# A change to a kernel

A Trainium2 kernel in raw Bass. Each change is traced through the code before it is run; then its result is given, and at the end why.

## The inputs

The reference program's inputs, by name, type and shape:

~~~text
L0_attn_x: float32 [1, 4096, 512]
L0_attn_w_qkv: float32 [1536, 512]
L0_attn_w_out: float32 [512, 512]
L0_attn_w_c1: float32 [128, 512]
L0_attn_w_c2: float32 [1, 128]
L0_ffn_w_gate: int8 [512, 2048]
L0_ffn_w_up: int8 [512, 2048]
L0_ffn_w_down: int8 [2048, 512]
L0_ffn_s_gate: float32 [2048]
L0_ffn_s_up: float32 [2048]
L0_ffn_s_down: float32 [512]
~~~

## The kernel

This version passes the check below. Parts that the changes do not touch are left out, as marked.

~~~python
from contextlib import ExitStack
import concourse.bass as bass
from concourse import mybir
F32 = mybir.dt.float32
F16 = mybir.dt.float16
BF16 = mybir.dt.bfloat16
I32 = mybir.dt.int32
ALU = mybir.AluOpType
ACT = mybir.ActivationFunctionType
AX = mybir.AxisListType
P = 128
EMB = 512
HEADS = 16
HEAD_DIM = EMB // HEADS
HALF = HEAD_DIM // 2
WINDOW = 64
REACH = WINDOW + 32
INTER = 2048
EPS = 1e-5
SCALE = float(HEAD_DIM) ** -0.5
KC = EMB // P
TILE = 512
NB = TILE // P
HG = 4
NG = HEADS // HG
STEPS = NB * NG
X1_SCALE = 2.0 ** 10
PROB_BITS = 14
MASKED = -(2.0 ** 120)
EXPONENT_BITS = 0x7F800000
assert STEPS == INTER // P and WINDOW * 2 == P
def done(kind, instruction, steps=1):
    instruction.then_inc(kind[0], steps)
# ... lines 34 to 39 left out
def free_view(ap, dims, offset=0):
    return bass.AP(ap.tensor, ap.offset + offset, [list(ap.ap[0])] + [list(d) for d in dims])
def build(nc, x, xT, w_qkvT, w_outT, w_gate, w_up, w_down, s_gate, s_up, s_down, rope, mask_mid, mask_first, unit,
# ... lines 43 to 45 left out
    S = x.shape[0]
    NT = S // TILE
    ctx = ExitStack()
    with ctx:
        def sb(name, shape, dt):
            return ctx.enter_context(nc.sbuf_tensor(name, shape, dt))
        def sem(name):
            return ctx.enter_context(nc.semaphore(name))
# ... lines 54 to 104 left out
        def turned_block(z, j):
            return keysT[:, :, j + 1, :] if z else qkT[:, j, :, :]
        x_rows = qkT[:, 0:2, :, :].rearrange("p s h c -> p (s h c)").bitcast(F32).rearrange("p (b n) -> p b n", b=NB)
        fuse32 = fuse[:, :, :, :].rearrange("p s a t -> p (s a t)").bitcast(F32)
        ROPE_AT, SPLIT_AT = 8, (4, 12)
# ... lines 110 to 116 left out
        def halves(rows):
            return rows.bitcast(F16).rearrange("p (z h c) -> p z h c", z=2, h=HG)
# ... lines 119 to 122 left out
        FIRST_SPLIT = len(first_split)
# ... lines 124 to 126 left out
        FIRST_TURNED = len(first_probsT)
# ... lines 128 to 131 left out
        bank = [ctx.enter_context(nc.psum_tensor(f"bank{i}", [P, 512], F32)) for i in range(8)]
        bank32 = [b[:, :] for b in bank]
        S_BANKS, O_BANK = (4, 6, 5), 7
        FIRST_S_BANKS = (4, 1, 0)
        QK_BANKS = ((0, 1), (2, 3), (4, 7), (6, 5))
        FIRST_QK_BANKS = ((2, 3), (0, 1), (5, 6), (2, 3))
        FIRST_V_BANKS = (7, 1, 0, 3)
        FIRST_PROJ_BANKS = (2, 4, 6, 5)
        DOWN_BANKS = (5, 7)
        FIRST_PARTS = (2, 2, 1, 1)
        LAST_HALVES = (slice(0, 3 * EMB // 4), slice(3 * EMB // 4, EMB))
        STORED_HALVES = (slice(0, EMB // 2), slice(EMB // 2, EMB))
        LAST_BANKS = (6, 7)
        kept_v_weights = nc.dram_tensor("kept_v_weights", (P, NB - 1, HEADS * HEAD_DIM), F32, kind="Internal").ap()
        def ev(name, per_tile):
            return sem(name), per_tile
# ... lines 148 to 239 left out
        SETUP_MAXIMA = 2 * KC + NB + 2
# ... lines 241 to 243 left out
        V_SETUP_STEPS = 9
# ... lines 245 to 261 left out
        def wait_x1T(eng, f, half):
            wait(x1T_in[half], eng, f, 31)
# ... lines 264 to 269 left out
        def qk_banks(j, ffn):
            even, odd = (QK_BANKS if ffn else FIRST_QK_BANKS)[j]
            return bank32[even], bank32[odd]
        def pair_banks(i):
            return qk_banks(2 * i, True) + qk_banks(2 * i + 1, True)
# ... lines 275 to 278 left out
        def kept_products(i):
            return rope_other if i == 0 else [o_rows[:, n, :] for n in range(NB)]
        def turn_of(i):
            return i - 1
        def x_sums(i):
            flat = (ffn_tmp[:, :, :].rearrange("p a n -> p (a n)"), probs[:, :, :, :].rearrange("p a h c -> p (a h c)"))[i]
            return flat.rearrange("p (s k t) -> p s k t", s=4, k=KC // 2)
# ... lines 286 to 293 left out
        HALF_EMB = EMB // 2
        SWAPPED = 4 * P
# ... lines 296 to 299 left out
        def added_v_weights(n):
            return v_cross[:, 1 + n, :, :, :].rearrange("p h z d -> p (h z d)").bitcast(F32)                .rearrange("p (k t) -> p k t", k=KC // 2)
        def v_places(i):
            front, back = bank32[2 * i], bank32[2 * i + 1]
            return front[:, 0:HALF_EMB], front[:, HALF_EMB:], back[:, 0:HALF_EMB], back[:, HALF_EMB:]
        V_FIRST, V_FIFTH, V_SIXTH, V_THIRD, V_SEVENTH, V_SECOND, V_FOURTH = range(7)
# ... lines 306 to 318 left out
        def added_out(n):
            home = (wg, wu)[n // 2]
            return home[:, n % 2 * (KC // 2):(n % 2 + 1) * (KC // 2), 0:SWAPPED].bitcast(F32)
        def o_places(i):
            return tuple(bank32[b][:, 0:HALF_EMB] for b in ((0, 1, 4, 6), (2, 3, 4, 6))[i])
# ... lines 324 to 328 left out
        def o_kept_rows(i):
            first, second, third, fourth = o_kept_products(i)
            return (free_view(first, [[2 * HALF_EMB, 2], [1, HALF_EMB]]), free_view(third, [[HALF_EMB, 2], [1, HALF_EMB]]))
        SUM_BACK_RIGHT = (0, 0)
        SUM_FRONT_LEFT = (1, 4)
        SUM_SECOND = (2, 1)
        SUM_THIRD = (3, 3)
        SUM_FOURTH = (4, 2)
        SUM_BACK = (5, 5)
        SUM_BACK_LEFT = (6, 6)
        SUM_FRONT = (7, 7)
        def wait_o_sum(eng, a, i, place):
            wait(o_summed, eng, a - 1, 8 * i + place[i])
        O_FIRST, O_SEVENTH, O_SECOND, O_SIXTH, O_FIFTH, O_FOURTH = range(6)
        def v_bank(j):
            return bank32[FIRST_V_BANKS[j]]
        def proj_bank(j):
            return bank32[FIRST_PROJ_BANKS[j]]
        def s_bank(s, ffn):
            return bank32[S_BANKS[s % 3] if ffn or s >= 3 else FIRST_S_BANKS[s]]
        def split_place(s, ffn):
            return xT_slots[s % 2] if ffn else first_split[s % FIRST_SPLIT]
        def probsT_place(s, ffn):
            return (xT_slots[2:] + y_slots)[s % 4] if ffn else first_probsT[s % FIRST_TURNED]
# ... lines 353 to 357 left out
        def wait_v_cross(eng, a, j):
            wait(v_cross_in[j], eng, a, 31)
# ... lines 360 to 363 left out
        def rows_place(ffn):
            return x_rows if ffn else x1
# ... lines 366 to 499 left out
            def body(t, attn, ffn, more, first_x1=False):
                a, f = t, t - 1
                if attn:
                    turn_qk(a, 0)
                    if first_x1:
                        for j in range(NB):
                            turn_x1(f, j)
                    for j in range(1, NB - 1):
                        turn_qk(a, j)
                    for j in range(2):
                        cross_v(a, j)
                    for s in range(STEPS):
                        turn_probs(a, s, ffn)
                        if s < 2:
                            cross_v(a, NB - 2 + s)
                        if s in (3, 5):
                            turn_qk(a, NB - 1, (s // 2 - 1,))
                        if s in (6, 8, 10, 12):
                            load_rows(a, s // 2 - 3)
                    if more:
                        for j in range(NB):
                            load_xT(a + 1, j)
                        load_tables(a + 1)
                    wait(proj_done, sp, a, NB - 1)
                    sp.sem_inc(passed, 1)
                    for j in range(NB):
                        turn_x1(a, j)
# ... lines 527 to 697 left out
            def body(t, attn, ffn, more, loads=False):
                a, f = t, t - 1
                if attn:
                    for j in range(1, NB):
                        split_low(a, j, ffn)
                for s in range(STEPS):
                    if attn and s:
                        split_probs(a, s - 1, ffn)
                    if s:
                        split_fuse(f, s - 1)
                    if attn and 5 <= s < 9:
                        add_out_weights(a, f, s - 5)
                    if attn and 11 <= s < 15:
                        add_front_o(a, f, s - 11)
                    if loads and s in (6, 8, 10, 12):
                        if s == 6:
                            wait(qk_low, pool, 0, NB - 1)
                            pool.sem_inc(passed, 1)
                            wait(pv_done, pool, 0, STEPS - 1)
                        part = slice((s // 2 - 3) * STEPS // 4, (s // 2 - 2) * STEPS // 4)
                        pool.dma_start(wd[:, part, :], w_down.rearrange("(s p) n -> p s n", p=P)[:, part, :])\
                            .then_inc(wd_in, 16)
                if attn:
                    split_probs(a, STEPS - 1, ffn)
                split_fuse(f, STEPS - 1)
                if attn:
                    for j in range(NB):
                        invert_deviation1(a, j)
                        if j == 1:
                            reload_columns(a)
                for j in range(NB):
                    i = 2 + j % 2
                    wait(ln2_chain, pool, f, 4 * j + 3)
                    done(rstd2, pool.tensor_tensor(rstd[:, i:i + 1], mean_var[:, i, 1:2], half_power[:, :], ALU.pow))
                    if attn and j >= 2:
                        for kept in range(2 * j - 4, 2 * j - 2):
                            keep_x1(a, kept, ffn)
                if more:
                    split_low(a + 1, 0, ffn)
# ... lines 737 to 749 left out
            def quarter(dst, lhsT, rhs, onto=False):
                return product(dst, [(lhsT[:, k, :], rhs[:, k, :]) for k in range(KC // 2)], onto)
# ... lines 752 to 793 left out
            def pair_sixth(a, i):
                wait(products_kept, pe, a - 1, 4 * turn_of(i))
                done(sixth_product, quarter(pair_banks(i)[2], x_sums(i)[:, 2, :, :], w_sums[:, 1, :, :], True))
            def pair_seventh(a, i):
                wait(products_kept, pe, a - 1, 4 * turn_of(i) + 2)
                done(seventh_product, quarter(pair_banks(i)[2], x_sums(i)[:, 0, :, :], w_sums[:, 2, :, :], True))
# ... lines 800 to 837 left out
            def values_seventh(a, i):
                wait(v_products_kept[i], pe, a - 1, 2)
                done(v_product[i], quarter(v_places(i)[3], x_sums(i)[:, 0, :, :], added_v_weights(1), True))
# ... lines 841 to 946 left out
                def quarter(dst, lhsT, rhs):
                    return product(dst, [(lhsT[:, k, :], rhs[:, k, :]) for k in range(KC // 2)])
# ... lines 949 to 1063 left out
            def body(t, attn, ffn, more):
                a, f = t, t - 1
                if attn:
                    project_values(a)
                for s in range(STEPS):
                    gate_bank, up_bank = bank32[2 * (s % 2)], bank32[2 * (s % 2) + 1]
                    rows = slice(0, TILE)
                    if s == 0 and not attn:
                        wait(columns_in, pe, f - 1, 31)
                        wait(proj_read, pe, f, 1)
                        wait_x1T(pe, f, 0)
                        rows = slice(TILE // 2, TILE)
                        inner(wg, s, gate_bank, slice(0, TILE // 2))
                    if s == 0:
                        pe.wait_ge(wffn_in, 2 * 16)
                        for half in range(2):
                            wait_x1T(pe, f, half)
                    if s == 0:
                        wait(columns_in, pe, f - 1, 31)
                    if s >= 2:
                        wait(gated, pe, f, s - 2)
                    elif attn:
                        wait(v_added, pe, a - 1, 2 * s + 1)
                    elif s == 1:
                        wait(proj_read, pe, f, 3)
                    done(gate_done, inner(wg, s, gate_bank, rows))
                    if s >= 2:
                        wait(fused, pe, f, s - 2)
                    done(up_done, inner(wu, s, up_bank))
                    if attn:
                        if s == 0:
                            scores(a, 2, ffn)
                        if s % 2:
                            for done_s in (s - 3, s - 2):
                                if done_s >= 0:
                                    weigh_v(a, done_s, ffn)
                            for next_s in (s + 2, s + 3):
                                if next_s < STEPS:
                                    scores(a, next_s, ffn)
                if attn:
                    project_o_pair(a, 0)
                    weigh_v(a, STEPS - 2, ffn)
                    weigh_v(a, STEPS - 1, ffn)
                    project_o_pair(a, 1)
                for j in range(NB):
                    down(f, j, attn)
                    if more and j == 1:
                        spread_maximum(a)
                if more:
                    for i in range(2):
                        project_pair(a + 1, i)
                    begin_values(a + 1)
            bodies(pe, first, body)
        @block.scalar
        def _(act):
            def copy(dst, src, scale=1.0):
                return act.activation(dst, src, ACT.Copy, scale=scale)
            def keep_fuse_high(f, s):
                wait(fused, act, f, s)
                done(fuse_high, copy(fuse[:, s, 0, :], ffn_tmp[:, s % 2, :]))
            def gate_tanh(f, s):
                wait(gate_done, act, f, s)
                if s >= 2:
                    wait(fuse_low, act, f, s - 2)
                done(tanh_done, act.activation(ffn_tmp[:, s % 2, :], bank32[2 * (s % 2)], ACT.Tanh,
                                                scale=tanh_scale[:, s:s + 1]))
            def split_high(a, j, ffn, parts=range(4)):
                wait(rope_done, act, a, j)
                if j >= 2:
                    wait_qkT(act, a, j - 2)
                for i in parts:
                    z, odd = i // 2, i % 2
                    src = free_view(rope_place(j, ffn)[2 * odd], [[HALF, HEADS], [0, 2], [1, HALF]], z * EMB // 2)
                    twice = slice(0, 2) if z == 0 else slice(0, 4, 2)
                    done(qk_high, copy(qk_split[j % 2][:, z, :, twice, odd * HALF:(odd + 1) * HALF], src))
            def keep_v(a, j, ffn):
                if ffn:
                    wait(proj_done, act, a - 1, j)
                    wait(v_added, act, a - 1, j)
                    done(v_high, copy(v_own[:, j, :, 0, :], v_rows(j).rearrange("p (h d) -> p h d", h=HEADS)))
                    return
                if j == 0:
                    act.wait_ge(v_setup, V_SETUP_STEPS)
                wait(v_done, act, a, j)
                done(v_high, copy(v_own[:, j, :, 0, :], v_bank(j).rearrange("p (h d) -> p h d", h=HEADS),
                                  v_scale[:, 1:2]))
            def keep_value_product(a, i, dst, src, n):
                wait(v_product[i], act, a - 1, n)
                done(v_products_kept[i], copy(dst, src, v_scale[:, 1:2]))
            def keep_values_first(a, i):
                if i == 0:
                    wait(pair_summed, act, a - 1, 3 * turn_of(1) + 2)
                keep_value_product(a, i, v_rows(2 * i)[:, 0:HALF_EMB], v_places(i)[3], V_FIRST)
            def keep_values_fifth(a, i):
                keep_value_product(a, i, v_rows(2 * i + 1)[:, HALF_EMB:], v_places(i)[1], V_FIFTH)
            def keep_values_sixth(a, i):
                keep_value_product(a, i, v_rows(2 * i)[:, HALF_EMB:], v_places(i)[3], V_SIXTH)
            def keep_values_seventh(a, i):
                keep_value_product(a, i, v_rows(2 * i + 1)[:, 0:HALF_EMB], v_places(i)[3], V_SEVENTH)
            def carry_v(a):
                wait(scale_chain, act, a - 1, 7)
                wait_v_cross(act, a - 1, NB - 1)
                copy(v_cross[0:WINDOW, 0, :, :, :].rearrange("p h z d -> p (h z d)"),
                     v_cross[0:WINDOW, NB, :, :, :].rearrange("p h z d -> p (h z d)"), carry_scale[0:WINDOW, :])
            def keep_first(a, i):
                wait(first_product, act, a - 1, turn_of(i))
                done(products_kept, copy(kept_products(i)[0], pair_banks(i)[2]))
            def keep_fifth(a, i):
                wait(fifth_product, act, a - 1, turn_of(i))
                done(products_kept, copy(kept_products(i)[1], pair_banks(i)[1]))
            def keep_sixth(a, i):
                wait(sixth_product, act, a - 1, turn_of(i))
                done(products_kept, copy(kept_products(i)[2], pair_banks(i)[2]))
            def keep_seventh(a, i):
                wait(seventh_product, act, a - 1, turn_of(i))
                done(products_kept, copy(kept_products(i)[3], pair_banks(i)[2]))
            def load_v_weights(a):
                wait(pv_done, act, a, STEPS - 1)
                act.sem_inc(passed, 1)
                act.wait_ge(v_weights_kept, 3 * 16)
                done(v_weights_in, act.dma_start(v_cross[:, 1:NB, :, :, :].rearrange("p b h z d -> p b (h z d)").bitcast(F32),
                                                 kept_v_weights), 16)
            def keep_o_first(a, i):
                wait(o_product, act, a - 1, 6 * i + O_FIRST)
                wait(*((probs_low, act, a, STEPS - 2) if i else (fuse_low, act, a - 1, STEPS - 2)))
                done(o_first_kept, copy(o_kept_products(i)[0], o_places(i)[0]))
            def squares(dst, src, unused):
                act.activation(unused, src, ACT.Square, accum_out=dst).then_inc(v_setup, 1)
            def exponentials(a, s, ffn):
                wait(bias_done, act, a, s)
                wait(sum_inverted, act, a, s - 2)
                for h in range(HG):
                    unit = s_bank(s, ffn)[:, h * P:(h + 1) * P]
                    last = act.activation(unit, unit, ACT.Exp,
                                          bias=neg_max[:, s % 2, h // 3, h % 3:h % 3 + 1], scale=qk_scale[:, 2:3],
                                          accum_out=row_sum[:, s % 2, h:h + 1])
                done(exp_done, last)
            def keep_probs_high(a, s, ffn):
                if s == 0 and ffn:
                    wait(v_product[1], act, a - 1, V_FOURTH)
                buffers = 2 if ffn else FIRST_SPLIT
                if s >= buffers:
                    wait_probsT(act, a, s - buffers, ffn)
                wait(probs_ready, act, a, s)
                done(probs_high, copy(split_place(s, ffn)[:, 0, :, :], probs_place(s, ffn)))
            def split_x1_high(a, j, ffn):
                wait(x1_ready, act, a, j)
                done(x1_high, copy(x1_split[:, j, 0, :], rows_place(ffn)[:, j, :], X1_SCALE))
            def first():
                a, ffn = 0, False
                act.wait_ge(wv_in, 16)
                squares(largest[:, 3:4], wqkv[:, :, 2 * EMB:], wd32[:, 0:KC * EMB].rearrange("p (k n) -> p k n", k=KC))
                split_high(a, 0, ffn)
                act.wait_ge(next_xT_in, 16)
                squares(largest[:, 4:5], next_xT, wg[:, 0:2, :].rearrange("p k n -> p (k n)").bitcast(F32))
                split_high(a, 1, ffn)
                exponentials(a, 0, ffn)
                exponentials(a, 1, ffn)
                keep_v(a, 0, ffn)
                keep_probs_high(a, 0, ffn)
                for s in range(2, STEPS):
                    exponentials(a, s, ffn)
                    if s == 2:
                        split_high(a, 2, ffn)
                    keep_probs_high(a, s - 1, ffn)
                    if s in (5, 7, 9):
                        keep_v(a, s // 2 - 1, ffn)
                    if s in (5, 6):
                        split_high(a, 3, ffn, range(2 * (s - 5), 2 * (s - 4)))
                keep_probs_high(a, STEPS - 1, ffn)
                split_high(a + 1, 0, True)
                keep_first(a + 1, 1)
                for j in range(2):
                    split_x1_high(a, j, ffn)
                split_high(a + 1, 1, True)
                keep_fifth(a + 1, 1)
                keep_sixth(a + 1, 1)
                keep_seventh(a + 1, 1)
                carry_v(a + 1)
                for j in range(2, NB):
                    split_x1_high(a, j, ffn)
            def body(t, attn, ffn, more):
                a, f = t, t - 1
                if attn:
                    keep_values_first(a, 0)
                    keep_values_fifth(a, 0)
                    keep_values_first(a, 1)
                    keep_values_sixth(a, 0)
                    keep_values_fifth(a, 1)
                    keep_values_seventh(a, 0)
                    keep_values_sixth(a, 1)
                    split_high(a, 2, ffn)
                    keep_values_seventh(a, 1)
                    split_high(a, 3, ffn)
                    keep_v(a, 0, ffn)
                    keep_v(a, 1, ffn)
                    exponentials(a, 0, ffn)
                    keep_v(a, 2, ffn)
                    keep_v(a, NB - 1, ffn)
                    exponentials(a, 1, ffn)
                for s in range(STEPS):
                    if attn and s >= 2 and s % 2 == 0:
                        keep_probs_high(a, s - 1, ffn)
                    if attn and s >= 2:
                        exponentials(a, s, ffn)
                    if attn and s >= 2 and s % 2:
                        keep_probs_high(a, s - 1, ffn)
                    if attn and s == 0:
                        wait(v_low, act, a, 1)
                    gate_tanh(f, s)
                    if attn and s - 1 in SPLIT_AT:
                        wait_qkT(act, a, 2 + SPLIT_AT.index(s - 1))
                    if attn and s == 0:
                        keep_probs_high(a, s, ffn)
                    if attn and s == 1:
                        wait(qk_low, act, a, NB - 1)
                    if s:
                        keep_fuse_high(f, s - 1)
                if attn:
                    keep_probs_high(a, STEPS - 1, ffn)
                keep_fuse_high(f, STEPS - 1)
                if attn:
                    for i in range(2):
                        keep_o_first(a, i)
                    if more:
                        load_v_weights(a)
                    for j in range(NB):
                        split_x1_high(a, j, ffn)
                for j in range(NB):
                    if more and j == 2:
                        keep_first(a + 1, 0)
                    if more and j == 3:
                        keep_fifth(a + 1, 0)
                        keep_sixth(a + 1, 0)
                    wait(y_ready, act, f, j)
                    cols = STORED_HALVES[1] if not attn and j == NB - 1 else slice(0, EMB)
                    dst = out[bass.ds(f * TILE + j * P, P), cols]
                    act.dma_start(dst, x1[:, j, cols]).then_inc(y_moved[j], 16)
                if more:
                    keep_seventh(a + 1, 0)
                    keep_first(a + 1, 1)
                    split_high(a + 1, 0, ffn)
                    keep_fifth(a + 1, 1)
                    keep_sixth(a + 1, 1)
                    split_high(a + 1, 1, ffn)
                    keep_seventh(a + 1, 1)
                    carry_v(a + 1)
            for k in range(KC):
                act.dma_start(xT_sb[:, 0:2, k, :], xT[k * P:(k + 1) * P, 0:2 * P].rearrange("p (b t) -> p b t", b=2))\
                    .then_inc(first_xT_in[k], 16)
            act.dma_start(raw_const[:, 0:P], mask_first).then_inc(const_in, 16)
            act.dma_start(raw_const[:, P:2 * P], mask_mid).then_inc(const_in, 16)
            act.dma_start(raw_const[:, 2 * P:3 * P], unit).then_inc(const_in, 16)
            for src, dst in ((s_gate, s_raw[:, 0:STEPS]), (s_up, s_raw[:, STEPS:2 * STEPS])):
                act.dma_start(dst, src).then_inc(const_in, 16)
            act.wait_ge(consts_ready, 1)
            copy(warm[:, :], tanh_scale[:, 0:1])
            bodies(act, first, body)
        @block.vector
        def _(dve):
            def rope_products(a, j, ffn, parts=range(4), paired=False):
                even, odd = qk_banks(j, ffn)
                heads = [[HALF, 2 * HEADS], [1, HALF]]
                def table(i):
                    return free_view(tables[:, j, i, :], [[0, 2 * HEADS], [1, HALF]])
                if parts[0] == 0 and not paired:
                    wait(qk_done, dve, a, j)
                if j >= 2 and parts[0] == 0:
                    wait(qk_high, dve, a, 4 * (j - 2) + 3)
                    wait_qk_low(dve, a, j - 2)
                place = rope_place(j, ffn)
                for part in parts:
                    i = ((3, 0, 1, 2) if ffn else (0, 3, 1, 2))[part]
                    src = (even, odd, odd, even)[i]
                    dst = src if ffn and part % 2 else place[i]
                    last = dve.tensor_tensor(free_view(dst, heads), free_view(src, heads), table(i), ALU.mult)
                if parts[-1] == 3:
                    done(rope_read, last)
            def rope_sums(a, j, ffn):
                place = rope_place(j, ffn)
                even, odd = qk_banks(j, ffn) if ffn else (place[0], place[2])
                wait(rope_read, dve, a, j)
                dve.tensor_tensor(place[0], even, place[1], ALU.subtract)
                done(rope_done, dve.tensor_tensor(place[2], odd, place[3], ALU.add))
            def first_split_low(j):
                for i in range(4):
                    wait(qk_high, dve, 0, 4 * j + i)
                    last = dve.tensor_tensor(*low_operands(j, i, False), ALU.subtract)
                last.then_inc(first_qk_low, 1)
            def add_front_even(a, i):
                front_even = pair_banks(i)[0]
                wait(products_kept, dve, a - 1, 4 * turn_of(i))
                wait(second_product, dve, a - 1, turn_of(i))
                done(pair_summed, dve.tensor_tensor(front_even, front_even, kept_products(i)[0], ALU.add))
            def add_back_odd(a, i):
                wait(products_kept, dve, a - 1, 4 * turn_of(i) + 3)
                done(pair_summed, dve.tensor_tensor(pair_banks(i)[3], kept_products(i)[1], kept_products(i)[3], ALU.add))
            def add_front_odd(a, i):
                front_odd = pair_banks(i)[1]
                wait(qk_done, dve, a, 2 * i)
                done(pair_summed, dve.tensor_tensor(front_odd, front_odd, kept_products(i)[2], ALU.add))
            def rope_front(a, i):
                add_front_even(a, i)
                wait(pair_summed, dve, a - 1, 3 * turn_of(i))
                rope_products(a, 2 * i, True, range(2), paired=True)
                add_back_odd(a, i)
                add_front_odd(a, i)
                wait(pair_summed, dve, a - 1, 3 * turn_of(i) + 2)
                rope_products(a, 2 * i, True, range(2, 4), paired=True)
                rope_sums(a, 2 * i, True)
            def rope_back(a, i):
                wait(qk_done, dve, a, 2 * i + 1)
                rope_products(a, 2 * i + 1, True, paired=True)
            def add_back_o(a, n):
                front_low, front_high, back_low, back_high = o_quarters(1)
                if n == 0:
                    wait(o_kept, dve, a, STEPS // 2 - 2)
                    last = dve.tensor_tensor(added_o(1, 2), front_low, back_low, ALU.subtract)
                elif n == 1:
                    wait(o_kept, dve, a, STEPS // 2 - 1)
                    last = dve.tensor_tensor(added_o(1, 0), back_low, back_high, ALU.add)
                elif n == 2:
                    wait(back_o_added, dve, a - 1, 1)
                    last = dve.tensor_tensor(added_o(1, 1), added_o(1, 0), front_low, ALU.subtract)
                else:
                    wait(back_o_added, dve, a - 1, 2)
                    last = dve.tensor_tensor(added_o(1, 3), front_high, added_o(1, 1), ALU.subtract)
                done(back_o_added, last)
            def sum_o_second(a, i):
                first, second, third, fourth = o_kept_products(i)
                wait(o_first_kept, dve, a - 1, i)
                wait(*((fuse_low, dve, a - 1, STEPS - 1) if i else (probs_low, dve, a, STEPS - 2)))
                wait(o_product, dve, a - 1, 6 * i + O_SIXTH)
                done(o_summed, dve.tensor_tensor(second, o_places(i)[2], first, ALU.add))
            def sum_o_third(a, i):
                first, second, third, fourth = o_kept_products(i)
                wait_o_sum(dve, a, i, SUM_SECOND)
                if i:
                    wait(probs_low, dve, a, STEPS - 1)
                done(o_summed, dve.tensor_tensor(third, o_places(i)[3], second, ALU.add))
            def sum_o_fourth(a, i):
                first, second, third, fourth = o_kept_products(i)
                wait(*((probs_low, dve, a, STEPS - 1) if i else (fuse_low, dve, a - 1, STEPS - 1)))
                wait(o_product, dve, a - 1, 6 * i + O_FIFTH)
                wait_o_sum(dve, a, i, SUM_SECOND)
                done(o_summed, dve.tensor_tensor(fourth, o_places(i)[1], second, ALU.add))
            def add_to_rows(rows, values):
                return dve.scalar_tensor_tensor(out=rows, in0=values, scalar=v_scale[:, 0:1], in1=rows,
                                                op0=ALU.mult, op1=ALU.add)
            def add_back_right(a, i):
                if i == 0:
                    dve.wait_ge(rows_in, a * 16 * NB)
                wait(o_product, dve, a - 1, 6 * i + O_SEVENTH)
                done(o_summed, add_to_rows(x_rows[:, 2 * i + 1, HALF_EMB:], o_places(i)[3]))
            def add_front_left(a, i):
                wait(o_product, dve, a - 1, 6 * i + O_SECOND)
                done(o_summed, add_to_rows(x_rows[:, 2 * i, 0:HALF_EMB], o_places(i)[0]))
            def add_back(a, i):
                wait_o_sum(dve, a, i, SUM_THIRD)
                wait_o_sum(dve, a, i, SUM_FOURTH)
                rows = x_rows[:, 2 * i + 1, :].rearrange("p (z n) -> p z n", z=2)
                done(o_summed, add_to_rows(rows, o_kept_rows(i)[1]))
            def add_back_left(a, i):
                wait(o_product, dve, a - 1, 6 * i + O_FOURTH)
                wait_o_sum(dve, a, i, SUM_BACK)
                done(o_summed, add_to_rows(x_rows[:, 2 * i + 1, 0:HALF_EMB], o_places(i)[2]))
            def add_front(a, i):
                wait_o_sum(dve, a, i, SUM_FRONT_LEFT)
                wait_o_sum(dve, a, i, SUM_FOURTH)
                rows = x_rows[:, 2 * i, :].rearrange("p (z n) -> p z n", z=2)
                done(o_summed, add_to_rows(rows, o_kept_rows(i)[0]))
            def add_front_right(a, i):
                wait(proj_done, dve, a, 2 * i + 1)
                wait_o_sum(dve, a, i, SUM_FRONT)
                done(proj_read, add_to_rows(x_rows[:, 2 * i, HALF_EMB:], o_places(i)[1]), 2)
            def add_v(a, j):
                i, back = j // 2, j % 2
                wait(v_products_kept[i], dve, a - 1, 2 + back)
                wait(v_product[i], dve, a - 1, V_FOURTH if back else V_SECOND)
                done(v_added, dve.scalar_tensor_tensor(out=v_rows(j), in0=bank32[j], scalar=v_scale[:, 1:2],
                                                       in1=v_rows(j), op0=ALU.mult, op1=ALU.add))
            def split_v(a, j, ffn):
                wait(v_high, dve, a, j)
                if ffn:
                    done(v_low, dve.tensor_tensor(v_own[:, j, :, 1, :], v_rows(j).rearrange("p (h d) -> p h d", h=HEADS),
                                                  v_own[:, j, :, 0, :], ALU.subtract))
                    return
                done(v_low, dve.scalar_tensor_tensor(out=v_own[:, j, :, 1, :],
                                                      in0=v_bank(j).rearrange("p (h d) -> p h d", h=HEADS),
                                                      scalar=v_scale[:, 1:2], in1=v_own[:, j, :, 0, :],
                                                      op0=ALU.mult, op1=ALU.subtract))
            def weights(a, s, ffn):
                wait(exp_done, dve, a, s)
                done(sum_inverted, dve.reciprocal(inv_sum[:, s % 2, :], row_sum[:, s % 2, :]))
                wait(sum_inverted, dve, a, s)
                inverse = free_view(inv_sum[:, s % 2, :], [[1, HG], [0, P]])
                wait(probs_low, dve, a, s - 2 if ffn else s - 4)
                units = s_bank(s, ffn).rearrange("p (h c) -> p h c", h=HG)
                done(probs_ready, dve.scalar_tensor_tensor(out=probs_place(s, ffn), in0=units, scalar=2.0 ** PROB_BITS,
                                                            in1=inverse, op0=ALU.mult, op1=ALU.mult))
# ... lines 1464 to 1469 left out
            def maxima(a, s, ffn):
                wait(scores_done, dve, a, s)
                if not ffn:
                    done(max_done, dve.tensor_reduce(row_max[:, s % 2, 0:2, 0:2],
                                                     s_bank(s, ffn).rearrange("p (i r c) -> p i r c", i=2, r=2),
                                                     AX.X, ALU.max))
                    return
                dve.memset(wait_taker[:, :], 0.0)
                for h in range(HG):
                    unit = s_bank(s, ffn)[:, h * P:(h + 1) * P]
                    last = dve.tensor_tensor_reduce(out=unit, in0=unit, in1=mask_tile[:, :], scale=1.0, scalar=MASKED,
                                                    op0=ALU.add, op1=ALU.max, accum_out=row_max[:, s % 2, h // 2, h % 2:h % 2 + 1])
                done(max_done, last)
            def bias(a, s):
                wait(max_done, dve, a, s)
                done(bias_done, dve.tensor_scalar(neg_max[:, s % 2, :, 0:3], row_max[:, s % 2, :, 0:2],
                                                   qk_scale[:, 3:4], None, ALU.mult))
            def swiglu(f, s):
                tmp = ffn_tmp[:, s % 2, :]
                wait(tanh_done, dve, f, s)
                done(gated, dve.scalar_tensor_tensor(out=tmp, in0=tmp, scalar=1.0, in1=bank32[2 * (s % 2)],
                                                      op0=ALU.add, op1=ALU.mult))
                wait(up_done, dve, f, s)
                wait(gated, dve, f, s)
                done(fused, dve.scalar_tensor_tensor(out=tmp, in0=bank32[2 * (s % 2) + 1],
                                                      scalar=fuse_scale[:, s:s + 1], in1=tmp,
                                                      op0=ALU.mult, op1=ALU.mult))
# ... lines 1497 to 1512 left out
            def start_x1(a, j, ffn):
                wait(proj_read, dve, a, j)
                moments(ln1_chain, a, 3 * j, rows_place(ffn)[:, j, :], j % 2)
# ... lines 1516 to 1583 left out
                for i in range(2):
                    front_low, front_high, back_low, back_high = x_quarters(i)
                    dve.wait_ge(x_summed[0], n + i + 1)
                    done(x_summed, dve.tensor_tensor(x_sums(i)[:, 2, :, :], x_sums(i)[:, 1, :, :], front_low, ALU.subtract))
                for i in range(2):
                    front_low, front_high, back_low, back_high = x_quarters(i)
                    done(x_summed, dve.tensor_tensor(x_sums(i)[:, 0, :, :], front_low, back_low, ALU.subtract))
                for i in range(2):
                    front_low, front_high, back_low, back_high = x_quarters(i)
                    dve.wait_ge(x_summed[0], n + i + 3)
                    done(x_summed, dve.tensor_tensor(x_sums(i)[:, 3, :, :], front_high, x_sums(i)[:, 2, :, :], ALU.subtract))
            def next_scales(a, ffn):
                big, bits = power[:, 0:1], power[:, 0:1].bitcast(I32)
                if ffn:
                    wait(xmax_spread, dve, a - 1, 0)
                    done(xmax_read, dve.tensor_reduce(big, bank32[0][:, 0:P], AX.X, ALU.max))
                    wait(xmax_read, dve, a - 1, 0)
                done(scale_chain, dve.tensor_scalar(big, big if ffn else power[:, 4:5], 1e-12, None, ALU.max))
                wait(scale_chain, dve, a, 0)
                done(scale_chain, dve.tensor_scalar(bits, bits, EXPONENT_BITS, None, ALU.bitwise_and))
                wait(scale_chain, dve, a, 1)
                done(scale_chain, dve.tensor_tensor(wider[:, :], big, last_power[:, :], ALU.max))
                wait(scale_chain, dve, a, 2)
                dve.tensor_copy(last_power[:, :], big)
                done(scale_chain, dve.tensor_tensor(new_scale[:, 0:1], wider[:, :], power[:, 1:2], ALU.mult))
                wait(scale_chain, dve, a, 3)
                dve.tensor_scalar(qk_scale[:, 2:3], new_scale[:, 0:1], new_scale[:, 0:1], SCALE, ALU.mult, ALU.mult)
                done(scale_chain, dve.reciprocal(new_scale[:, 1:2], new_scale[:, 0:1]))
                wait(scale_chain, dve, a, 4)
                dve.tensor_scalar(qk_scale[:, 3:4], qk_scale[:, 2:3], -1.0, None, ALU.mult)
                done(scale_chain, dve.tensor_tensor(carry_scale[:, :], qk_scale[:, 0:1], new_scale[:, 1:2], ALU.mult))
                wait(scale_chain, dve, a, 5)
                done(scale_chain, dve.tensor_copy(qk_scale[:, 0:2], new_scale[:, :]))
                done(scale_chain, dve.tensor_tensor(v_scale[:, :], new_scale[:, :], v_ratio[:, :], ALU.mult))
            def start_tables(a):
                dve.wait_ge(tables_in, (a + 1) * 16)
                flat = tables[:, :, :, :].rearrange("p b c i -> p (b c i)")
                done(tables_scaled, dve.tensor_scalar(flat, flat, qk_scale[:, 1:2], None, ALU.mult))
                wait(tables_scaled, dve, a, 0)
            def attention_step(a, s, ffn):
                if ffn and s >= 4 and s % 2 == 0:
                    keep_o(a, s // 2 - 2)
                early = ffn and s % 2
                if early and s > 1:
                    weights(a, s, ffn)
                if s + 1 < STEPS and (s or not ffn):
                    maxima(a, s + 1, ffn)
                    bias(a, s + 1)
                if not early and (s or not ffn):
                    weights(a, s, ffn)
            before = keysT[:, :, 0, WINDOW:P]
            def carry_keys(a):
                wait(scale_chain, dve, a - 1, 7)
                wait_qkT(dve, a - 1, NB - 1)
                done(k_carried, dve.tensor_scalar(before, keysT[:, :, NB, WINDOW:P], carry_scale[:, :], None, ALU.mult))
            def first_fuse_scales():
                dve.tensor_scalar(power[:, 2:3].bitcast(I32), power[:, 2:3].bitcast(I32), EXPONENT_BITS, None, ALU.bitwise_and)\
                    .then_inc(fuse_inverted, 1)
                dve.wait_ge(fuse_inverted, 1)
                dve.reciprocal(fuse_inv[:, :], power[:, 2:3]).then_inc(fuse_inverted, 1)
                dve.wait_ge(sdown_in, 16)
                dve.tensor_scalar(sdown[:, :], sdown[:, :], power[:, 2:3], 2.0 ** 18, ALU.mult, ALU.mult)\
                    .then_inc(sdown_scaled, 1)
                dve.wait_ge(fuse_inverted, 2)
                dve.tensor_scalar(fuse_scale[:, :], fuse_scale[:, :], fuse_inv[:, :],
                                  0.5 * 2.0 ** -18 / X1_SCALE ** 2, ALU.mult, ALU.mult)
            def first():
                a, ffn = 0, False
                start_tables(a)
                rope_products(a, 0, ffn)
                rope_sums(a, 0, ffn)
                rope_products(a, 1, ffn, range(2))
                first_split_low(0)
                rope_products(a, 1, ffn, range(2, 4))
                rope_sums(a, 1, ffn)
                first_v_bounds()
                first_split_low(1)
                first_v_scale()
                for s in range(2):
                    maxima(a, s, ffn)
                    bias(a, s)
                rope_products(a, 2, ffn)
                weights(a, 0, ffn)
                maxima(a, 2, ffn)
                bias(a, 2)
                weights(a, 1, ffn)
                split_v(a, 0, ffn)
                maxima(a, 3, ffn)
                bias(a, 3)
                rope_products(a, 3, ffn)
                weights(a, 2, ffn)
                for s in range(3, STEPS):
                    attention_step(a, s, ffn)
                    if s >= 7 and s % 2:
                        keep_o(a, (s - 7) // 2)
                    if s in (5, 7, 9):
                        split_v(a, s // 2 - 1, ffn)
                    if s == 10:
                        first_fuse_scales()
                    if s == 12:
                        take_x1(a, 0, ffn)
                next_scales(a, ffn)
                start_x1(a, 0, ffn)
                carry_keys(a + 1)
                start_tables(a + 1)
                take_x1(a, 1, ffn)
                keep_o(a, STEPS // 2 - 3)
                start_x1(a, 1, ffn)
                rope_products(a + 1, 0, True)
                keep_o(a, STEPS // 2 - 2)
                for j in range(2):
                    finish_x1(a, j, ffn)
                rope_sums(a + 1, 0, True)
                dve.wait_ge(v_setup, V_SETUP_STEPS + 1)
                take_x1(a, 2, ffn)
                start_x1(a, 2, ffn)
                keep_o(a, STEPS // 2 - 1)
                rope_products(a + 1, 1, True)
                rope_sums(a + 1, 1, True)
                split_x1(a, 0, ffn)
                split_x1(a, 1, ffn)
                finish_x1(a, 2, ffn)
                take_x1(a, 3, ffn)
                start_x1(a, 3, ffn)
                split_x1(a, 2, ffn)
                finish_x1(a, 3, ffn)
                split_x1(a, 3, ffn)
                rope_front(a + 1, 1)
                rope_back(a + 1, 1)
                rope_sums(a + 1, NB - 1, True)
            def front(t, more, attn=True):
                a, f, ffn = t, t - 1, True
                if attn:
                    add_v(a, 0)
                    add_v(a, 1)
                    for j in range(2):
                        split_v(a, j, ffn)
                    for s in range(2):
                        maxima(a, s, ffn)
                        bias(a, s)
                    add_v(a, 2)
                    add_v(a, 3)
                    weights(a, 0, ffn)
                    split_v(a, 2, ffn)
                    split_v(a, NB - 1, ffn)
                    weights(a, 1, ffn)
                for s in range(STEPS):
                    if s:
                        swiglu(f, s - 1)
                    if attn:
                        attention_step(a, s, ffn)
                swiglu(f, STEPS - 1)
                if attn:
                    keep_o(a, STEPS // 2 - 2)
                    add_back_o(a, 0)
                    add_back_right(a, 0)
                    add_front_left(a, 0)
                    sum_o_second(a, 0)
                    sum_o_third(a, 0)
                    sum_o_fourth(a, 0)
                    add_back(a, 0)
                    add_back_left(a, 0)
                    add_front(a, 0)
                    add_front_right(a, 0)
                    keep_o(a, STEPS // 2 - 1)
                    add_back_o(a, 1)
                    add_back_o(a, 2)
                    add_back_right(a, 1)
                    start_x1(a, 0, ffn)
                    sum_o_second(a, 1)
                    add_back_o(a, 3)
                    sum_o_fourth(a, 1)
                    sum_o_third(a, 1)
                    add_front_left(a, 1)
                    start_x1(a, 1, ffn)
                    finish_x1(a, 0, ffn)
                    add_back(a, 1)
                    add_back_left(a, 1)
                    add_front(a, 1)
                    add_front_right(a, 1)
                    start_x1(a, 2, ffn)
                    finish_x1(a, 1, ffn)
                    split_x1(a, 0, ffn)
                    start_x1(a, 3, ffn)
                    split_x1(a, 1, ffn)
                    finish_x1(a, 2, ffn)
                    if more:
                        tile_maximum(a)
                    finish_x1(a, 3, ffn)
                    for j in range(2, NB):
                        split_x1(a, j, ffn)
                start_y(f, 0)
                if more:
                    sum_x(a + 1, f)
                    next_scales(a, ffn)
                for j in range(1, NB - 1):
                    start_y(f, j)
                    finish_y(f, j - 1)
            def back(t, more):
                a, f, ffn = t, t - 1, True
                start_y(f, NB - 1)
                finish_y(f, NB - 2)
                if more:
                    carry_keys(a + 1)
                    start_tables(a + 1)
                finish_y(f, NB - 1)
                if more:
                    rope_front(a + 1, 0)
                    rope_back(a + 1, 0)
                    rope_sums(a + 1, 1, True)
                    rope_front(a + 1, 1)
                    rope_back(a + 1, 1)
                    rope_sums(a + 1, NB - 1, True)
            def last_body(t):
                front(t, False, False)
                start_last_y(t - 1)
                finish_last_y(t - 1)
            def first_v_bounds():
                roots, bits = power[:, 3:5], power[:, 3:5].bitcast(I32)
                dve.wait_ge(v_spread, 1)
                dve.tensor_scalar(power[:, 2:3], power[:, 2:3], 1e-12, None, ALU.max)
                dve.tensor_scalar(bits, bits, 1, EXPONENT_BITS, ALU.logical_shift_right, ALU.bitwise_and)\
                    .then_inc(v_setup, 1)
                dve.wait_ge(v_setup, 4)
                dve.tensor_scalar(roots, roots, 2.0 ** 64, 2.0 ** -40, ALU.mult, ALU.max).then_inc(v_setup, 1)
                dve.reciprocal(v_ratio[:, 0:1], power[:, 1:2]).then_inc(v_setup, 1)
            def first_v_scale():
                dve.wait_ge(v_setup, 6)
                dve.scalar_tensor_tensor(out=wider[:, :], in0=power[:, 3:4], scalar=0.125, in1=v_ratio[:, 0:1],
                                         op0=ALU.mult, op1=ALU.mult).then_inc(v_setup, 1)
                dve.wait_ge(v_setup, 7)
                dve.reciprocal(v_ratio[:, 1:2], wider[:, :])
                dve.tensor_scalar(v_ratio[:, 0:1], wider[:, :], 2.0 ** -PROB_BITS, None, ALU.mult).then_inc(v_setup, 1)
                dve.wait_ge(v_setup, 8)
                dve.tensor_tensor(v_scale[:, :], qk_scale[:, 0:2], v_ratio[:, :], ALU.mult).then_inc(v_setup, 1)
                dve.wait_ge(v_setup, V_SETUP_STEPS)
                dve.tensor_copy(first_unscale[:, :], v_scale[:, 0:1]).then_inc(v_setup, 1)
            count = [SETUP_MAXIMA - 2]
            def chained(instruction):
                count[0] += 1
                instruction.then_inc(setup, 1)
                dve.wait_ge(setup, count[0])
            dve.memset(row_max[:, :, :, :].rearrange("p i r c -> p (i r c)"), 0.0)
            dve.memset(v_cross[0:WINDOW, 0, :, :, :].rearrange("p h z d -> p (h z d)"), 0.0)
            done(k_carried, dve.memset(before, 0.0))
            def x_maximum(j):
                wait_xT(dve, 0, j)
                dve.tensor_reduce(x_max[:, j:j + 1], xT_sb[:, j, :, :].rearrange("p k t -> p (k t)"), AX.X, ALU.max,
                                  apply_absolute_value=True).then_inc(setup, 1)
            for k in range(KC):
                dve.wait_ge(wq_even_in[k], 16)
                dve.tensor_reduce(part_max[:, k:k + 1], wqkv[:, k, 0:EMB], AX.X, ALU.max,
                                  apply_absolute_value=True).then_inc(setup, 1)
            for j in range(2):
                x_maximum(j)
            for k in range(KC):
                dve.wait_ge(wq_odd_in[k], 16)
                dve.tensor_reduce(part_max[:, KC + k:KC + k + 1], wqkv[:, k, EMB:2 * EMB], AX.X, ALU.max,
                                  apply_absolute_value=True).then_inc(setup, 1)
            for j in range(2, NB):
                x_maximum(j)
            dve.wait_ge(setup, SETUP_MAXIMA - 2)
            dve.tensor_reduce(largest[:, 0:1], x_max[:, :], AX.X, ALU.max).then_inc(setup, 1)
            dve.tensor_reduce(largest[:, 1:2], part_max[:, :], AX.X, ALU.max).then_inc(setup, 1)
            count[0] += 2
            dve.wait_ge(const_in, 5 * 16)
            dve.tensor_copy(mask_start[:, :], raw_const[:, 0:P])
            dve.tensor_copy(mask_tile[:, :], raw_const[:, P:2 * P])
            dve.tensor_copy(unit_rows[:, :], raw_const[:, 2 * P:3 * P])
            dve.tensor_scalar(tanh_scale[:, :], s_raw[:, 0:STEPS], 0.5 / X1_SCALE, None, ALU.mult)
            dve.tensor_tensor(fuse_scale[:, :], s_raw[:, 0:STEPS], s_raw[:, STEPS:2 * STEPS], ALU.mult)\
                .then_inc(consts_ready, 1)
            dve.wait_ge(pool_setup, 2)
            big = power[:, 0:2]
            chained(dve.tensor_scalar(big, big, 1e-12, None, ALU.max))
            chained(dve.tensor_scalar(big.bitcast(I32), big.bitcast(I32), EXPONENT_BITS, None, ALU.bitwise_and))
            dve.tensor_copy(last_power[:, :], power[:, 0:1])
            chained(dve.tensor_scalar(power[:, 1:2], power[:, 1:2], 0.125, None, ALU.mult))
            chained(dve.tensor_tensor(qk_scale[:, 0:1], power[:, 0:1], power[:, 1:2], ALU.mult))
            dve.tensor_scalar(qk_scale[:, 2:3], qk_scale[:, 0:1], qk_scale[:, 0:1], SCALE, ALU.mult, ALU.mult)
            chained(dve.reciprocal(qk_scale[:, 1:2], qk_scale[:, 0:1]))
            dve.tensor_scalar(qk_scale[:, 3:4], qk_scale[:, 2:3], -1.0, None, ALU.mult)
# ... lines 1866 to 1869 left out
_OUT = (1, 4096, 512)
def kernel(L0_attn_x, L0_attn_w_qkv, L0_attn_w_out, L0_attn_w_c1, L0_attn_w_c2, L0_ffn_w_gate, L0_ffn_w_up,
# ... lines 1872 to 1909 left out
    args = [nc.dram_tensor(n, a.shape, mybir.dt.from_np(a.dtype), kind="ExternalInput").ap()
            for n, a in arrays.items()]
    out = nc.dram_tensor("out", (n_rows, EMB), F32, kind="ExternalOutput").ap()
# ... lines 1913 to 1916 left out
~~~

## The check

Each version is built for the chip and then run in the instruction-level simulator with its race detector on. The run must end, and the outputs must be finite and agree with the reference within bounds. A version can fail by a data race, a semaphore race, a deadlock, NaN or inf, wrong values, a read of memory that it has not written, or a refusal by the build. The simulator fills memory that was never written with NaN and refuses most reads of bytes that still belong to an earlier tile.

## Change 1, to the kernel above

~~~diff
--- before.py
+++ after.py
@@ -1240,14 +1240,14 @@
                 keep_sixth(a + 1, 1)
                 keep_seventh(a + 1, 1)
                 carry_v(a + 1)
+                keep_values_first(a + 1, 0)
+                keep_values_fifth(a + 1, 0)
+                keep_values_first(a + 1, 1)
                 for j in range(2, NB):
                     split_x1_high(a, j, ffn)
             def body(t, attn, ffn, more):
                 a, f = t, t - 1
                 if attn:
-                    keep_values_first(a, 0)
-                    keep_values_fifth(a, 0)
-                    keep_values_first(a, 1)
                     keep_values_sixth(a, 0)
                     keep_values_fifth(a, 1)
                     keep_values_seventh(a, 0)
@@ -1255,12 +1255,12 @@
                     split_high(a, 2, ffn)
                     keep_values_seventh(a, 1)
                     split_high(a, 3, ffn)
+                    exponentials(a, 0, ffn)
                     keep_v(a, 0, ffn)
                     keep_v(a, 1, ffn)
-                    exponentials(a, 0, ffn)
+                    exponentials(a, 1, ffn)
                     keep_v(a, 2, ffn)
                     keep_v(a, NB - 1, ffn)
-                    exponentials(a, 1, ffn)
                 for s in range(STEPS):
                     if attn and s >= 2 and s % 2 == 0:
                         keep_probs_high(a, s - 1, ffn)
@@ -1308,6 +1308,9 @@
                     split_high(a + 1, 1, ffn)
                     keep_seventh(a + 1, 1)
                     carry_v(a + 1)
+                    keep_values_first(a + 1, 0)
+                    keep_values_fifth(a + 1, 0)
+                    keep_values_first(a + 1, 1)
             for k in range(KC):
                 act.dma_start(xT_sb[:, 0:2, k, :], xT[k * P:(k + 1) * P, 0:2 * P].rearrange("p (b t) -> p b t", b=2))\
                     .then_inc(first_xT_in[k], 16)
@@ -1716,17 +1719,16 @@
                 if attn:
                     add_v(a, 0)
                     add_v(a, 1)
-                    for j in range(2):
-                        split_v(a, j, ffn)
                     for s in range(2):
                         maxima(a, s, ffn)
                         bias(a, s)
-                    add_v(a, 2)
-                    add_v(a, 3)
+                        add_v(a, 2 + s)
                     weights(a, 0, ffn)
-                    split_v(a, 2, ffn)
-                    split_v(a, NB - 1, ffn)
+                    for j in range(2):
+                        split_v(a, j, ffn)
                     weights(a, 1, ffn)
+                    for j in range(2, NB):
+                        split_v(a, j, ffn)
                 for s in range(STEPS):
                     if s:
                         swiglu(f, s - 1)
~~~

### Trace

1. Diff, in order.
 - Hunk 1, ACT `first()`: `keep_values_first(a + 1, 0)`, `keep_values_fifth(a + 1, 0)` and `keep_values_first(a + 1, 1)` are added after `carry_v(a + 1)` and before the loop `for j in range(2, NB): split_x1_high(a, j, ffn)`. They touch v_rows(0), v_rows(1), v_rows(2), banks 1 and 3, and semaphores pair_summed, v_product[i], v_products_kept[i].
 - Hunk 1, ACT `body`: the same three calls leave the head.
 - Hunk 2, ACT `body`: `exponentials(a, 0)` goes before keep_v 0, 1, and `exponentials(a, 1)` before keep_v 2, 3. Touches S banks 4 and 6, exp_done, v_high.
 - Hunk 3, ACT `body` tail under `more`: the three calls come after `carry_v(a + 1)`.
 - Hunk 4, DVE `front`: `add_v(a, 2 + s)` moves into the maxima loop; split_v 0, 1 go between weights 0 and 1; split_v 2, 3 go after weights 1. Touches banks 2 and 3, v_added, v_low, probs_ready.

2. DVE `front` against ACT `body`, hunks 2 and 4 together. Could the two in-order streams cross?
 - DVE: add_v 0, add_v 1, maxima 0, bias 0, add_v 2, maxima 1, bias 1, add_v 3, weights 0, split_v 0, 1, weights 1, split_v 2, 3.
 - ACT: sixth(0), fifth(1), seventh(0), sixth(1), split_high 2, seventh(1), split_high 3, exp 0, keep_v 0, 1, exp 1, keep_v 2, 3.
 - add_v(a, 0) waits `v_products_kept[0]` index 2, and add_v(a, 1) index 3. The increments for i = 0 are first, fifth, sixth, seventh, all before exp 0 on ACT. add_v 2 and 3 need the same of i = 1, also before exp 0.
 - exp 0 waits `bias_done` 0, which DVE reaches after add_v 0 and 1. keep_v 0 and 1 wait v_added 0 and 1. exp 1 waits bias 1, ahead of weights 0 on DVE. keep_v 2 and 3 wait v_added 2 and 3, also ahead of weights 0.
 - weights 0 waits exp_done 0; split_v 0, 1 wait v_high 0, 1, which ACT issues straight after exp 0 with no need of weights 0. weights 1 waits exp 1; split_v 2, 3 wait v_high 2, 3. Each arrow goes forward, so there is no cycle here.

3. Is any wait in this region met by the wrong increment? v_added is incremented only by add_v on DVE, in order 0, 1, 2, 3 as before. v_high and v_low also keep their order. The PE waits `wait(v_added, pe, a - 1, 2 * s + 1)` for s = 0 (index 1) and s = 1 (index 3) still mean those additions. The PE's s = 0 gate needs only index 1, and index 3 comes before weights 0. ACT's `wait(v_low, act, a, 1)` before gate_tanh(f, 0) stands after keep_v 3. DVE reaches split_v 1 after weights 0, which needs exp 0 and whatever earlier probs_low there is. It is satisfied.

4. PSUM in `front`: add_v 2 reads `bank32[2]` and add_v 3 reads `bank32[3]`, while exp 0 works in S bank 4 and maxima 1 in bank 6. With index 1 reached, PE may write gate bank 0 and up bank 1 for s = 0. DVE's add_v 2 and 3 are on banks 2 and 3, and PE's s = 1 gate waits v_added 3. No bank is shared between two engines without a wait that orders them.

5. Now the moved block at the body tail. keep_values_first(a + 1, 0) has `wait(pair_summed, act, a - 1, 3 * turn_of(1) + 2)`, and turn_of(1) = 0, so it asks for index 2 of the tile's pair sums. Those are produced in rope_front(a + 1, 1) in DVE `back`. There, in order: start_y 3, finish_y 2, carry_keys, start_tables, finish_y 3, rope_front(0), rope_back(0), rope_sums, rope_front(1).
 - turn_of(0) = -1, so pair 0's sums have indices -3 to -1 and pair 1's 0 to 2. Index 2 is `add_front_odd(a + 1, 1)`.
 - ACT has by then stored all y rows, kept pair 0 and pair 1 products, and issued split_high 0 and 1. What does rope_front(1) still need from ACT? products_kept index 3 of pair 1 (keep_seventh(1), already issued), and `qk_high` 4 * 0 + 3 for rope_products with j = 2, from split_high(a + 1, 0), also issued. The following rope_back(1) has j = 3 and needs split_high 1, issued too.
 - The tail shows no cycle. v_product's first increments come from begin_values(a + 1), left out, and project_values, left out. PE runs into the next body's project_values without needing a later ACT step among the printed lines. The place behind v_rows is left out, so its earlier readers cannot be checked.

6. The same block in ACT `first()`, a = 0. The order is now: split_high(1, 0), keep_first(1, 1), split_x1_high(0, 0), split_x1_high(0, 1), split_high(1, 1), keep_fifth, keep_sixth, keep_seventh, carry_v(1), keep_values_first(1, 0), keep_values_fifth(1, 0), keep_values_first(1, 1), and only then split_x1_high(0, 2) and split_x1_high(0, 3).
 - keep_values_first(1, 0) waits `pair_summed` of a - 1 = 0, index 2. Which instruction in the first tile makes it? Only pair 1 is taken in DVE `first()`, through `rope_front(a + 1, 1)`. Its three increments are add_front_even (index 0), add_back_odd (1), add_front_odd (2).
 - Where is that on DVE? The printed tail reads: split_x1(a, 0), split_x1(a, 1), finish_x1(a, 2), take_x1(a, 3), start_x1(a, 3), split_x1(a, 2), finish_x1(a, 3), split_x1(a, 3), `rope_front(a + 1, 1)`. So split_x1 for j = 2 and 3 precede the awaited increment in the same in-order stream.

7. What does split_x1(a, 2) need? Its body is in the left-out lines 1516 to 1583, so its wait cannot be quoted. The printed facts: ACT's split_x1_high writes `x1_split[:, j, 0, :]` and increments `x1_high`. Every printed DVE split of this form takes the high half as its operand and waits for it: split_v has `wait(v_high, dve, a, j)` and subtracts `v_own[:, j, :, 0, :]`; first_split_low waits qk_high. A low half is the remainder after the rounded high half, so the DVE step has to read what ACT wrote, and a race-checked version has to order that read after the ACT write.
 - Given that, the ring is: ACT at keep_values_first(1, 0) waits pair_summed index 2; DVE cannot reach add_front_odd(1, 1) before split_x1(0, 2); split_x1(0, 2) waits x1_high for j = 2; that is incremented by split_x1_high(0, 2), queued on ACT behind the blocked wait.
 - Could another increment release pair_summed? rope_front(a + 1, 0) occurs only in `back`, later on DVE. No printed increment comes earlier.

8. Did the previous order have this ring? split_x1_high(0, 2) and (0, 3) followed carry_v, which waits scale_chain (next_scales, early in DVE `first`) and v_cross. keep_values_first(1, 0) came at the head of the body, after both. The ring appears with the new placement, on every schedule, since both queues issue in order.

9. Weighing. The reordering of exponentials, keep_v, add_v and split_v closes by step 2, and the body tail closes by step 5 as far as printed. The first tile holds a circular wait between ACT and DVE, resting only on split_x1 waiting for its high half. It is independent of timing and would come before any comparison of values. The forecast is that the simulator stops with ACT at pair_summed and DVE at x1_high for block 2.

Verdict before the run: it deadlocks (chance of passing: 6 in 100).

### Result

The version deadlocked.

~~~text
DeadlockException: Deadlock detected!
simulate(): machine quiescent with 8 timeline(s) still parked — deadlock:
  Core 0: DVE waits for ACT, ACT waits for DVE.
  The program has branches, so an instruction said to be still to come may never run.
  Core 0: DVE is stuck at I-6644 (TensorScalarPtr, kernel.py:1526): x1_high (Sem123) is 2 and must be >= 3. ACT I-5387 (Activation, kernel.py:1120) would add 1, but comes 4 instructions after I-5380, where ACT is stuck; 9 more instructions would add to it.
  Core 0: ACT is stuck at I-5380 (EventSemaphore, just before kernel.py:1120): pair_summed (Sem125) is 0 and must be >= 3. DVE I-6651 (TensorTensor, kernel.py:1360) would add 1, but comes 4 instructions after I-6644, where DVE is stuck; 14 more instructions would add to it.
  Core 0: PL is stuck at I-919 (EventSemaphore, just before kernel.py:650): x1_ready (Sem165) is 3 and must be >= 4. DVE I-6646 (TensorScalarPtr, kernel.py:1522) would add 1, but comes 1 instruction after I-6644, where DVE is stuck; 12 more instructions would add to it.
  Core 0: PE is stuck at I-8724 (FusedRegOps, just before kernel.py:747): v_products_kept0 (Sem129) is 0 and must be >= 1. ACT I-5381 (Activation, kernel.py:1120) would add 1, but comes 1 instruction after I-5380, where ACT is stuck; 7 more instructions would add to it.
  Core 0: SP is stuck at I-199 (EventSemaphore, just before kernel.py:462): x1_low (Sem166) is 2 and must be >= 3. DVE I-6644 (TensorScalarPtr, kernel.py:1526) would add 1, but DVE is stuck 
~~~

## Trying a fix

Steps 6 and 7 of the trace already found this ring. DVE stops with `x1_high` at 2, needing 3 from the block 2 copy; ACT stops before it with `pair_summed` at 0, needing 3. The moved calls must follow both remaining `split_x1_high` calls.

~~~diff
--- before.py
+++ after.py
@@ -1241,9 +1241,9 @@
                 keep_seventh(a + 1, 1)
                 carry_v(a + 1)
+                for j in range(2, NB):
+                    split_x1_high(a, j, ffn)
                 keep_values_first(a + 1, 0)
                 keep_values_fifth(a + 1, 0)
                 keep_values_first(a + 1, 1)
-                for j in range(2, NB):
-                    split_x1_high(a, j, ffn)
             def body(t, attn, ffn, more):
                 a, f = t, t - 1
~~~

ACT now issues both remaining high halves before it waits for `pair_summed`, so DVE can reach `rope_front(a + 1, 1)`. The three calls still end `first()`, and ACT's order into the next body is the one that passed before. No count or space changes. The remaining risk is the new order of `weights` and `split_v`, which never ran; left-out places such as `v_rows` and `probs_place` could make it race. Chance of passing: 83 in 100.

The patched version passed the check.

The pass confirms the ring as the fault, and the patch cures it by moving three calls, adding no wait; the patched version was not run on a chip. It gives up the early placement in `first()`: with the calls last there, ACT's order up to the next body is again that of the kernel before the change. The body-tail move and the reorderings stay, tested only together. The forecast's doubt about `v_rows` and `probs_place` rested on left-out lines.

## Why change 1 failed

Each engine issues its stream in order, so a wait holds everything queued behind it, including what the other engine needs to meet that wait. The rule comes from the code and the message; the Trainium skill also describes the ScalarE and VectorE queues as strict FIFO. Before the change, both remaining `split_x1_high` calls preceded `keep_values_first` on ACT. A chip would very likely hang too.

The trace in hindsight. Steps 6 and 7 decided it, and both hold.

Step 1 is false where it lists "banks 1 and 3": `keep_values_fifth(a, 0)` reads `v_places(0)[1]`, which is `front[:, HALF_EMB:]` in bank 0, so the banks are 0, 1 and 3. The ring does not rest on this.

Step 8 is false where it puts `next_scales` "early in DVE `first`": the call stands after the loop of attention steps, late in `first()`. It still precedes every `split_x1` there, so the step's conclusion holds.

Step 7 inferred the `x1_high` wait from left-out lines, and the message confirmed it. Step 5 left the readers of `v_rows` and the PE feed open. The patched version keeps the body-tail move and the reorderings of steps 2 to 4, and the check raised no objection to them.

To carry over. When calls are moved earlier on one in-order engine, list what now queues behind their first wait, and check whether the engine that must meet that wait needs any of it first, separately in the first tile and in the repeated body.
